# A change to a kernel

A Trainium2 kernel in Tile for eight cores. Each change is traced through the code before it is run; then its result is given, and at the end why.

## The inputs

From the reference program:

~~~python
kernel_name = 'mk_recurrent_d1_jaxref_r4_c8fdad'
~~~

The reference program's inputs, by name, type and shape, before any split over the cores:

~~~text
L0_attn_x: bfloat16 [4, 1024, 256]
L0_attn_w_qkv: bfloat16 [768, 256]
L0_attn_w_out: bfloat16 [256, 256]
L0_ffn_wqkv: bfloat16 [2, 256, 1536]
L0_ffn_q_scale: bfloat16 [2, 64]
L0_ffn_k_scale: bfloat16 [2, 64]
L0_ffn_wo: bfloat16 [2, 512, 256]
L0_ffn_ln_g: bfloat16 [2, 256]
L0_ffn_ln_b: bfloat16 [2, 256]
L0_ffn_w1: bfloat16 [2, 256, 1364]
L0_ffn_b1: bfloat16 [2, 1364]
L0_ffn_w2: bfloat16 [2, 682, 256]
L0_ffn_b2: bfloat16 [2, 256]
~~~

## The kernel

This version passes the check below. Lines that stand in the diff are not repeated here, as marked.

~~~python
import numpy as np
import ml_dtypes
from concourse import mybir
import concourse.bass as bass
BF = mybir.dt.bfloat16
F32 = mybir.dt.float32
H16 = mybir.dt.float16
A = mybir.AluOpType
F = mybir.ActivationFunctionType
NEG = -1e20
HID = 682
CH = [(0, 128), (128, 128), (256, 128), (384, 128), (512, 128), (640, 42)]
def input_shard_spec():
    return {"L0_attn_x": (("core_a", "core_b"), None, None)}
def _pack(c, dt):
    off, o, parts = {}, 0, []
    for k, v in c.items():
        off[k] = (o, v.shape[1])
        parts.append(v)
        o += v.shape[1]
    return np.concatenate(parts, 1).astype(dt), off
def _consts():
    p = np.arange(128)
    col = np.arange(128)
    j = p[:, None]
    i = col[None, :]
    prev = np.where(i <= j, 0.0, NEG)
    own = np.where(i >= j, 0.0, NEG)
    c = {"ident": np.eye(128)}
    perm = np.zeros((128, 256))
    for sw in range(2):
        for hh in range(2):
            for cc in range(4):
                for s in range(2):
                    for f in range(8):
# ... lines 36 to 51 stand in the diff
        w = np.zeros((128, 128))
        for cc in range(4):
            g[32 * cc + 16, 8 * (4 * k + cc) + 7] = 1.0
            b[8 * (4 * k + cc):8 * (4 * k + cc) + 8, 32 * cc:32 * cc + 16] = 1.0
            hl = (cc % 2) * 4 + 2 * (k % 2) + cc // 2
            for d in range(16):
                w[hl * 16 + d, 32 * cc + d] = 1.0
        c[f"gden{k}"] = g
        c[f"gbc{k}"] = b
        if k < 2:
            c[f"wpad{k}"] = w
    for kd in range(2):
        m = np.full((128, 256), -1.0 / 256)
        m[p, kd * 128 + p] += 1.0
        c[f"cen{kd}"] = m
    c["oct"] = (p[:, None] % 8 == np.arange(512)[None, :] // 64) * 1.0
    c["ones256"] = np.full((128, 128), 1.0 / 256)
    late = c
    t = np.arange(-128, 512)
    f = p % 32
    inv = 1.0 / 10000.0 ** (2.0 * f / 64)
    ang = t[None, :] * inv[:, None]
# ... lines 74 to 80 stand in the diff
    def tab(t):
        ang = t[None, :] * inv8[:, None]
        return [np.cos(ang), sg[:, None] * np.sin(ang)]
    gtab, hm, sm = [], [], []
    for h in range(2):
        gtab.append(np.concatenate(tab(np.arange(512)) + tab(np.arange(-512, 0) if h else np.arange(512, 1024)), 1))
        hm.append(np.concatenate([prev if h else np.full((128, 128), NEG), own, prev, own], 1))
        gm = (((p % 32) // 8)[:, None] == np.arange(4)[None, :]) * 1.0
        one = lambda v: np.full((128, 1), v)
        sm.append(np.concatenate([one(float(h)), gm, one(1e-5), one(-30.0), one(15 * np.log(2.0)), one(-15.0),
                                  one(15 * np.log(2.0) + np.log(16.0)), one(0.0), np.zeros((128, 5))], 1))
    bf = ml_dtypes.bfloat16
    return (_pack(early, bf), _pack(late, bf), _pack(tl, np.float16), np.concatenate(gtab, 0).astype(np.float16),
# ... lines 94 to 100 stand in the diff
    tl_d = nc.inline_tensor(tl, name="ctab")
    gt_d = nc.inline_tensor(gtab, name="cgtab")
    hm_d = nc.inline_tensor(hm, name="chmask")
    sm_d = nc.inline_tensor(sm, name="csmall")
    x = ins["L0_attn_x"][0]
    out = outs[0].rearrange("b l d -> (b l) d")
    groups = [list(range(8))]
    from contextlib import ExitStack
    es = ExitStack()
    sb = es.enter_context(tc.sbuf_pool(name="sb", bufs=1))
    wk = es.enter_context(tc.sbuf_pool(name="wk", bufs=2)); w0 = es.enter_context(tc.sbuf_pool(name="w0", bufs=1))
# ... lines 112 to 120 stand in the diff
        return pM.tile(list(shape), dt, name=name, tag="mm")
    S.preload_act_table_set("natural_log_exp_and_others")
    pid = nc.partition_id()
    half = pid % 2
    es.enter_context(nc.allow_non_contiguous_dma("tiny parameter vectors"))
    ld = nc.sync.dma_start
    xt = sb.tile([128, 8, 256], BF, name="xt")
    ld(out=xt[:, 4:8, :], in_=x[bass.ds(half * 512, 512), :].rearrange("(a p) d -> p a d", p=128))
    ld(out=xt[:, 0:4, :], in_=x[bass.ds(512 - half * 512, 512), :].rearrange("(a p) d -> p a d", p=128))
    sm_t = sb.tile([128, 16], F32, name="smt")
    ld(out=sm_t[:], in_=sm_d[bass.ds(half * 128, 128), :])
    ce = sb.tile([128, early.shape[1]], BF, name="ce")
    ld(out=ce[:], in_=early_d[:, :])
    wqkv, wvl, wo, w1, w2 = [], [], [], [], []
    def load_qkv(l):
        t = p4.tile([128, 2, 1024], BF, name=f"wqkr{l}", tag="k4")
        ld(out=t[:], in_=ins["L0_ffn_wqkv"][l].rearrange("(k p) e -> p k e", p=128)[:, :, 0:1024])
        wqkv.append(t)
        t = sb.tile([128, 2, 512], BF, name=f"wv{l}")
        ld(out=t[:], in_=ins["L0_ffn_wqkv"][l].rearrange("(k p) e -> p k e", p=128)[:, :, 1024:1536])
        wvl.append(t)
    def load_ffn(l):
        t = sb.tile([128, 4, 256], BF, name=f"wo{l}")
        ld(out=t[:], in_=ins["L0_ffn_wo"][l].rearrange("(k p) e -> p k e", p=128))
        wo.append(t)
        t = sb.tile([128, 2, 2 * HID], BF, name=f"w1{l}")
        ld(out=t[:], in_=ins["L0_ffn_w1"][l].rearrange("(k p) e -> p k e", p=128))
        w1.append(t)
        t = sb.tile([128, 6, 256], BF, name=f"w2{l}")
        ld(out=t[:, 0:5, :], in_=ins["L0_ffn_w2"][l][0:640].rearrange("(k p) e -> p k e", p=128))
        ld(out=t[0:42, 5, :], in_=ins["L0_ffn_w2"][l][640:682])
        w2.append(t)
    load_qkv(0)
    qs32 = sb.tile([32, 2, 2, 2], BF, name="qs32")
    ld(out=qs32[:, 0], in_=ins["L0_ffn_q_scale"].rearrange("l (s f) -> f l s", f=32))
    ld(out=qs32[:, 1], in_=ins["L0_ffn_k_scale"].rearrange("l (s f) -> f l s", f=32))
    ct = sb.tile([128, tl.shape[1]], H16, name="ct")
    ld(out=ct[:], in_=tl_d[:, :])
# ... lines 159 to 165 stand in the diff
    hm_t = sb.tile([128, 512], BF, name="hmt")
    ld(out=hm_t[:], in_=hm_d[bass.ds(half * 128, 128), :])
    load_ffn(0)
    lgb = sb.tile([128, 2, 2, 2], BF, name="lgb")
    ld(out=lgb[:, 0], in_=ins["L0_ffn_ln_g"].rearrange("l (k p) -> p l k", p=128))
    ld(out=lgb[:, 1], in_=ins["L0_ffn_ln_b"].rearrange("l (k p) -> p l k", p=128))
    b1t = sb.tile([128, 4, 6], BF, name="b1t")
    b1v = ins["L0_ffn_b1"].rearrange("l (a h) -> (l a) h", a=2)
    for a in range(4):
        ld(out=b1t[:, a, 0:5], in_=b1v[a, 0:640].rearrange("(k p) -> p k", p=128))
    ld(out=b1t[0:42, :, 5], in_=b1v[:, 640:682].rearrange("a p -> p a"))
    b2t = sb.tile([128, 2, 2], BF, name="b2t")
    ld(out=b2t[:], in_=ins["L0_ffn_b2"].rearrange("l (k p) -> p l k", p=128))
    load_qkv(1)
    load_ffn(1)
    wos = sb.tile([128, 2, 256], BF, name="wos")
    ld(out=wos[:], in_=ins["L0_attn_w_out"].rearrange("(a p) d -> p a d", p=128))
    b2r = sb.tile([1, 256], BF, name="b2r")
    ld(out=b2r[:], in_=ins["L0_ffn_b2"][1:2, :])
    hflag = sm_t[:, 0:1]
    eps, cg, cln, cl, clk = (sm_t[:, k:k + 1] for k in (5, 6, 7, 8, 9))
    def C(n):
        for tt, of in ((ce, eoff), (cl_t, loff), (ct, toff)):
            if n in of:
                o, w = of[n]
# ... lines 191 to 213 stand in the diff
            V.bn_aggr(mv[:, a, :], st[:, a, :])
        S.activation(rs[:, sl], mv[:, sl, 1], F.Ln, bias=eps)
        S.activation(rs[:, sl], rs[:, sl], F.Exp, scale=-0.5)
        for a in range(4 * hb, 4 * hb + 4):
            V.tensor_scalar(out=xn[:, a, :], in0=xt[:, a, :], scalar1=mv[:, a, 0:1], scalar2=rs[:, a:a + 1],
                            op0=A.subtract, op1=A.mult)
        for kd in range(2):
# ... lines 221 to 258 stand in the diff
            cc.wait_inc(recv, 16, acquire=[ev[:]])
# ... lines 260 to 384 stand in the diff
            for pr in range(4):
# ... lines 386 to 391 stand in the diff
        for o in range(2):
# ... lines 393 to 400 stand in the diff
        lv = w0.tile([128, 512], F32, name="lv", tag="f3")
# ... lines 402 to 540 stand in the diff
    with tc.collective(replica_groups=groups, shared_outs=[e[:] for e in evs], sems=4) as cc:
        for t in range(4):
            p = mm("fp", (128, 256))
            for ci, (c0, cw) in enumerate(CH):
                T.matmul(p[:], ht[0:cw, ci, t * 128:t * 128 + 128], w2[1][0:cw, ci, :], start=(ci == 0), stop=False)
# ... lines 546 to 555 stand in the diff
            cc.wait_inc(cc.sems[t], 16, acquire=[evs[t][:]])
    for t in range(4):
        nc.sync.dma_start(out=ov[t], in_=evs[t][:])
    es.close()
~~~

## The check

Each version is built for the chip and then run in the instruction-level simulator with its race detector on. The run must end, and the outputs must be finite and agree with the reference within bounds. A version can fail by a data race, a semaphore race, a deadlock, NaN or inf, wrong values, a read of memory that it has not written, or a refusal by the build. The simulator fills memory that was never written with NaN and refuses most reads of bytes that still belong to an earlier tile. Tile gives a tile its slot at its first write; tiles of one tag take their slots in the order in which the code first writes them, while other ready work may be reordered; a deadlock over slots is found when the kernel is built.

## Change 1, to the kernel above

~~~diff
--- before.py
+++ after.py
@@ -36,16 +36,12 @@
                         perm[hh * 64 + cc * 16 + s * 8 + f, sw * 128 + hh * 64 + (s ^ sw) * 32 + cc * 8 + f] = 1.0
     c["perm"] = perm
     c["rep"] = (p[:, None] == col[None, :] % 32) * 1.0
-    for hg in range(2):
-        c[f"ssq{hg}"] = (col[None, :] // 16 == 4 * hg + p[:, None] // 32) * 1.0
-        c[f"kone{hg}"] = (np.arange(8)[None, :] == 4 * hg + p[:, None] // 32) * 1.0
-        c[f"bcq{hg}"] = (p[:, None] == 16 * (4 * hg + col[None, :] // 32)) * 1.0
+    for qk in range(2):
+        for hg in range(2):
+            c[f"ssq{qk}{hg}"] = (col[None, :] // 8 == 8 * qk + 4 * hg + p[:, None] // 32) * 1.0
+            c[f"bc{qk}{hg}"] = (p[:, None] == 8 * (8 * qk + 4 * hg + col[None, :] // 32)) * 1.0
     early = c
     c = {"mask": np.concatenate([prev, own, prev, own], 1)}
-    for e in range(2):
-        c[f"den{e}"] = np.broadcast_to((np.arange(32)[None, :] // 16 == e) * 1.0, (128, 32))
-    for q in range(4):
-        c[f"bcd{q}"] = (p[:, None] == 16 * (2 * q + col[None, :] // 64)) * 1.0
     for k in range(4):
         g = np.zeros((128, 135))
         b = np.zeros((128, 128))
@@ -74,7 +70,7 @@
     base = (2.0 * f + 0.4 * 64) / (1.4 * 64)
     sc = base[:, None] ** ((t[None, :] - 192) / 64.0)
     tl = {"lqc": (8.0 * np.cos(ang) * sc)[:, 128:], "lqs": (8.0 * np.sin(ang) * sc)[:, 128:],
-          "lkc": np.cos(ang) / sc / 16.0, "lks": np.sin(ang) / sc / 16.0}
+          "lkc": np.cos(ang) / sc, "lks": np.sin(ang) / sc}
     f8 = p % 8
     inv8 = 1.0 / 10000.0 ** (f8 / 8.0)
     sg = np.where((p // 32) % 2 == 1, 1.0, -1.0)
@@ -94,7 +90,17 @@
             np.concatenate(hm, 0).astype(bf), np.concatenate(sm, 0).astype(np.float32))
 def kernel(tc, ins, outs):
     nc = tc.nc
-    V, S, G, T = nc.vector, nc.scalar, nc.gpsimd, nc.tensor
+    class Ordered:
+        def __init__(self, eng):
+            self.eng = eng
+        def __getattr__(self, name):
+            f = getattr(self.eng, name)
+            def call(*a, **k):
+                r = f(*a, **k)
+                tc.keep_in_program_order(r)
+                return r
+            return call
+    V, S, G, T = Ordered(nc.vector), Ordered(nc.scalar), Ordered(nc.gpsimd), Ordered(nc.tensor)
     (early, eoff), (late, loff), (tl, toff), gtab, hm, sm = _consts()
     early_d = nc.inline_tensor(early, name="cearly")
     late_d = nc.inline_tensor(late, name="clate")
@@ -112,9 +118,7 @@
     pp = es.enter_context(tc.sbuf_pool(name="pp", bufs=4))
     p4 = es.enter_context(tc.sbuf_pool(name="p4", bufs=4))
     gk = es.enter_context(tc.sbuf_pool(name="gk", bufs=2))
-    gp = es.enter_context(tc.sbuf_pool(name="gp", bufs=4))
     pS = es.enter_context(tc.psum_pool(name="pS", bufs=2))
-    pG = es.enter_context(tc.psum_pool(name="pG", bufs=2))
     pA = es.enter_context(tc.psum_pool(name="pA", bufs=1))
     pM = es.enter_context(tc.psum_pool(name="pM", bufs=3))
     def mm(name="mm", shape=(128, 512), dt=F32):
@@ -159,7 +163,7 @@
     wg = ins["L0_attn_w_qkv"]
     wst = p4.tile([128, 6, 256], BF, name="wst", tag="k4")
     ld(out=wst[:], in_=wg.rearrange("(a p) d -> p a d", p=128))
-    gt_t = sb.tile([128, 2048], H16, name="gtt")
+    gt_t = sb.tile([128, 2048], H16, name="gtt", tag="gs")
     ld(out=gt_t[:], in_=gt_d[bass.ds(half * 128, 128), :])
     cl_t = sb.tile([128, late.shape[1]], BF, name="clt")
     ld(out=cl_t[:], in_=late_d[:, :])
@@ -191,23 +195,31 @@
                 return tt[:, o:o + w]
     ident = C("ident")
     wqkp = []
-    def permute_qk(l, eng):
+    def permute_qk(l, engs):
         t = sb.tile([128, 2, 2, 4, 128], BF, name=f"wqkp{l}")
         for qk in range(2):
             for kd in range(2):
                 for s in range(2):
-                    eng.tensor_copy(t[:, kd, qk].rearrange("p (hg s) (c f) -> p s hg c f", s=2, f=32)[:, s],
-                                    wqkv[l][:, kd, qk * 512:qk * 512 + 512].rearrange("p (hg c s f) -> p s hg c f", c=4, s=2, f=32)[:, s])
+                    engs[qk].tensor_copy(t[:, kd, qk].rearrange("p (hg s) (c f) -> p s hg c f", s=2, f=32)[:, s],
+                                         wqkv[l][:, kd, qk * 512:qk * 512 + 512].rearrange("p (hg c s f) -> p s hg c f", c=4, s=2, f=32)[:, s])
         wqkp.append(t)
+    def ecopy(eng, out_, in_):
+        if eng is S:
+            S.activation(out_, in_, F.Copy)
+        else:
+            eng.tensor_copy(out_, in_)
     st = sb.tile([128, 8, 6], F32, name="st")
     mv = sb.tile([128, 8, 2], F32, name="mv")
     rs = sb.tile([128, 8], F32, name="rs")
-    nmr = sb.tile([128, 8], F32, name="nmr")
     xn = p4.tile([128, 8, 256], H16, name="xn", tag="k4")
-    xnT = sb.tile([128, 2, 1024], H16, name="xnT")
+    xnT = sb.tile([128, 2, 1024], H16, name="xnT", tag="xg")
     identh = sb.tile([128, 128], H16, name="identh")
-    V.tensor_copy(identh[:], ident)
-    for hb in (1, 0):
+    vt = sb.tile([128, 5, 8, 66], H16, name="vt")
+    gV = sb.tile([128, 8, 16, 32], H16, name="gV")
+    G.memset(vt[:, :, :, 64:66], 1.0)
+    G.memset(gV[:], 1.0)
+    XF0 = sb.tile([128, 2, 642], H16, name="XF0")
+    def norm_in(hb):
         sl = slice(4 * hb, 4 * hb + 4)
         for a in range(4 * hb, 4 * hb + 4):
             V.bn_stats(st[:, a, :], xt[:, a, :])
@@ -221,38 +233,39 @@
             pt = mm("xtp", (128, 512), H16)
             for a in range(4):
                 T.transpose(pt[:, a * 128:a * 128 + 128], xn[:, 4 * hb + a, kd * 128:kd * 128 + 128], identh[:])
-            V.tensor_copy(xnT[:, kd, 512 * hb:512 * hb + 512], pt[:])
-    XF = sb.tile([128, 2, 642], H16, name="XF0")
-    V.tensor_copy(XF[:, :, 129:641], xnT[:, :, 512:1024])
-    V.tensor_scalar(out=XF[:, :, 0:129], in0=xnT[:, :, 383:512], scalar1=hflag, scalar2=None, op0=A.mult)
-    permute_qk(0, V)
+            ecopy((S, V)[kd], xnT[:, kd, 512 * hb:512 * hb + 512], pt[:])
+            if hb:
+                G.tensor_copy(XF0[:, kd, 129:641], xnT[:, kd, 512:1024])
+            else:
+                V.tensor_scalar(out=XF0[:, kd, 0:129], in0=xnT[:, kd, 383:512], scalar1=hflag, scalar2=None, op0=A.mult)
+    V.tensor_copy(identh[:], ident)
+    norm_in(1)
+    norm_in(0)
+    permute_qk(0, (V, G))
     rp = mm("repp", (128, 8))
     T.matmul(rp[:], C("rep")[0:32], qs32[:].rearrange("p a b c -> p (a b c)"), start=True, stop=True)
     qskf = sb.tile([128, 2, 2, 2], F32, name="qskf")
     V.tensor_copy(qskf[:].rearrange("p a b c -> p (a b c)"), rp[:])
     qskn = sb.tile([128, 2, 2, 2], F32, name="qskn")
     V.tensor_scalar(out=qskn[:], in0=qskf[:], scalar1=-1.0, scalar2=None, op0=A.mult)
-    qtab, ktab = [], []
-    def prep(l):
-        res = []
-        for qk, (cn, sn, w_) in enumerate((("lqc", "lqs", 512), ("lkc", "lks", 640))):
-            tb = sb.tile([128, 4, w_], H16, name=f"tab{l}{qk}", tag=f"tab{qk}")
-            s1, s2, n2 = qskf[:, qk, l, 0:1], qskf[:, qk, l, 1:2], qskn[:, qk, l, 1:2]
-            for k, (src, sc) in enumerate(((cn, s1), (sn, n2), (cn, s2), (sn, s1))):
-                V.tensor_scalar(out=tb[:, k, :], in0=C(src), scalar1=sc, scalar2=None, op0=A.mult)
-            res.append(tb)
-        qtab.append(res[0])
-        ktab.append(res[1])
-    prep(0)
+    tabs_l = {}
+    def prep(l, qk):
+        cn, sn, w_ = (("lqc", "lqs", 512), ("lkc", "lks", 640))[qk]
+        tb = sb.tile([128, 4, w_], H16, name=f"tab{l}{qk}", tag=f"tab{qk}")
+        s1, s2, n2 = qskf[:, qk, l, 0:1], qskf[:, qk, l, 1:2], qskn[:, qk, l, 1:2]
+        for k, (src, sc) in enumerate(((cn, s1), (sn, n2), (cn, s2), (sn, s1))):
+            V.tensor_scalar(out=tb[:, k, :], in0=C(src), scalar1=sc, scalar2=None, op0=A.mult)
+        tabs_l[l, qk] = tb
     lgf = sb.tile([128, 2, 2, 2], F32, name="lgf")
-    G.tensor_copy(lgf[:], lgb[:])
     b2f = sb.tile([128, 2, 2], F32, name="b2f")
-    G.tensor_copy(b2f[:], b2t[:])
     b1f = sb.tile([128, 4, 6], F32, name="b1f")
-    G.tensor_copy(b1f[:, :, 0:5], b1t[:, :, 0:5])
-    G.tensor_copy(b1f[0:42, :, 5:6], b1t[0:42, :, 5:6])
+    def small():
+        G.tensor_copy(lgf[:], lgb[:])
+        G.tensor_copy(b2f[:], b2t[:])
+        G.tensor_copy(b1f[:, :, 0:5], b1t[:, :, 0:5])
+        G.tensor_copy(b1f[0:42, :, 5:6], b1t[0:42, :, 5:6])
     def exchange(src, n, name):
-        ev = p4.tile([128, 8, n], H16, name=f"ev{name}", tag="k4" if n > 64 else f"ev{name}") if n > 64 else sb.tile([128, 8, n], H16, name=f"ev{name}")
+        ev = p4.tile([128, 8, n], H16, name=f"ev{name}", tag="k4") if n > 64 else sb.tile([128, 8, n], H16, name=f"ev{name}")
         with tc.collective(replica_groups=groups, shared_outs=[ev[:]], sems=1) as cc:
             (recv,) = cc.sems
             cc.remote_dma_broadcast_einops(ev[:], src, remote_sem=recv, repeat="R p f -> S p R f")
@@ -260,125 +273,263 @@
         return ev
     vpid = nc.vector.partition_id()
     slot = (vpid // 2) * 2
-    def layer(l, XF):
-        def wcol(kd, base, hg, s):
-            return wqkp[l][:, kd, base // 512, 2 * hg + s, :]
+    gQ = sb.tile([128, 2, 4, 512], H16, name="gQ")
+    gK = sb.tile([128, 2, 1024], H16, name="gK")
+    sS = []
+    gO = sb.tile([128, 4, 512], BF, name="gO")
+    wqT = sb.tile([128, 2, 2, 2, 2, 128], BF, name="wqT")
+    wvT = sb.tile([128, 2, 256], BF, name="wvT")
+    def gproj(th, ch, qk):
+        tabs = [gt_t[:, (2 * (1 - th) + k) * 512:(2 * (1 - th) + k) * 512 + 512] for k in range(2)]
+        ts = []
+        for sw in range(2):
+            p = mm("gp2")
+            for kd in range(2):
+                T.matmul(p[:], wqT[:, kd, qk, ch, sw, :], xnT[:, kd, 512 * th:512 * th + 512], start=(kd == 0), stop=(kd == 1))
+            r = gk.tile([128, 512], H16, name=f"gr{sw}")
+            ecopy(S, r[:], p[:])
+            t = gk.tile([128, 512], H16, name=f"gt{sw}")
+            V.tensor_tensor(out=t[:], in0=r[:], in1=tabs[sw], op=A.mult)
+            ts.append(t)
+        if qk:
+            V.tensor_tensor(out=gK[:, ch, 512 * th:512 * th + 512], in0=ts[0][:], in1=ts[1][:], op=A.add)
+        else:
+            t = gk.tile([128, 512], H16, name="gq", tag="gr0")
+            V.tensor_tensor(out=t[:], in0=ts[0][:], in1=ts[1][:], op=A.add)
+            for c in range(4):
+                V.tensor_scalar(out=gQ[:, ch, c, :], in0=t[:], scalar1=sm_t[:, 1 + c:2 + c], scalar2=None, op0=A.mult)
+    def gval(a):
+        p = mm("gv")
+        for b in range(2):
+            for kd in range(2):
+                T.matmul(p[:, b * 256:b * 256 + 256], xnT[:, kd, (a + b) * 128:(a + b) * 128 + 128], wvT[:, kd, :], start=(kd == 0), stop=(kd == 1))
+        ecopy(S, gV[:, a:a + 2, :, 0:16], p[:].rearrange("p (b h d) -> p b h d", b=2, d=16))
+    def gprep():
+        for kd in range(2):
+            for qk in (1, 0):
+                pt = mm("wqp")
+                for ch in range(2):
+                    T.matmul(pt[:, ch * 256:ch * 256 + 256], wst[:, 2 * qk + ch, kd * 128:kd * 128 + 128], C("perm"), start=True, stop=True)
+                ecopy(S, wqT[:, kd, qk].rearrange("p a b c -> p (a b c)"), pt[:])
+            pt = mm("wvp", (128, 256), BF)
+            for a in range(2):
+                T.transpose(pt[:, a * 128:a * 128 + 128], wst[:, 4 + a, kd * 128:kd * 128 + 128], ident)
+            ecopy(S, wvT[:, kd, :], pt[:])
+    def gstream():
+        units = [(g, m, cc) for g in range(4) for m in (4, 5, 6, 7, 0, 1, 2, 3) for cc in range(2)]
+        av, prev = None, None
+        def finish_unit(av, u, P):
+            g, m, cc = u
+            for hh in range(2):
+                pos = 2 * cc + hh
+                head = (g // 2) * 8 + hh * 4 + 2 * (g % 2) + cc
+                T.matmul(av[32 * pos:32 * pos + 32, :], gV[:, m, head, :], P[:, hh, :], start=(m == 4), stop=(m == 3), tile_position=(0, 32 * pos))
+            if m == 3 and cc == 1:
+                V.tensor_copy(gO[:, g, :], av[:])
+        avs = {}
+        for u in units:
+            g, m, cc = u
+            ch, c = g // 2, 2 * (g % 2) + cc
+            sps = pS.tile([128, 2, 512], F32, name="gSp", tag="S")
+            for hh in range(2):
+                rows = slice(64 * hh, 64 * hh + 64)
+                T.matmul(sps[:, hh, :], gK[rows, ch, m * 128:m * 128 + 128], gQ[rows, ch, c, :], start=True, stop=True)
+            P = pp.tile([128, 2, 512], BF, name="gP", tag="P")
+            S.activation(P[:], sps[:], F.Exp, scale=0.25, bias=cg)
+            if prev is not None:
+                finish_unit(avs[prev[0][0]], *prev)
+            if g not in avs:
+                avs[g] = pA.tile([128, 512], F32, name="gav", tag="gav")
+            prev = (u, P)
+            yield
+        finish_unit(avs[3], *prev)
+        woN = sb.tile([128, 2, 256], BF, name="woN")
+        pt = mm("woT", (128, 2, 256), BF)
+        for ch in range(2):
+            for a in range(2):
+                T.transpose(pt[:, ch, a * 128:a * 128 + 128], wos[:, a, ch * 128:ch * 128 + 128], ident)
+        V.tensor_copy(woN[:], pt[:])
+        woT = sb.tile([128, 4, 256], BF, name="woT")
+        for ch in range(2):
+            pt = mm("woP")
+            for g in range(2):
+                T.matmul(pt[:, g * 256:g * 256 + 256], C(f"wpad{g}"), woN[:, ch, :], start=True, stop=True)
+            V.tensor_copy(woT[:, 2 * ch:2 * ch + 2, :].rearrange("p a b -> p (a b)"), pt[:])
+        yield
+        dn = pA.tile([128, 64], F32, name="gdn", tag="gav")
+        for g in range(4):
+            for j in range(8):
+                T.matmul(dn[:], C(f"gden{g}")[:, 7 - j:135 - j], gO[:, g, 64 * j:64 * j + 64], start=(g == 0 and j == 0), stop=(g == 3 and j == 7))
+        grd = sb.tile([128, 64], F32, name="grd")
+        V.reciprocal(grd[:], dn[:])
+        grb = sb.tile([128, 8, 64], BF, name="grb")
+        V.tensor_tensor(out=grb[:], in0=C("oct").rearrange("p (j t) -> p j t", j=8), in1=grd[:].unsqueeze(1).to_broadcast([128, 8, 64]), op=A.mult)
+        yield
+        gOn = sb.tile([128, 4, 512], H16, name="gOn", tag="xg")
+        for g in range(4):
+            bp = mm("gbp")
+            T.matmul(bp[:], C(f"gbc{g}"), grb[:].rearrange("p j t -> p (j t)"), start=True, stop=True)
+            V.tensor_tensor(out=gOn[:, g, :], in0=gO[:, g, :], in1=bp[:], op=A.mult)
+            if g == 1:
+                yield
+        yield
+        sS.append(sb.tile([128, 4, 256], F32, name="sS", tag="gs"))
+        for t in range(4):
+            p = mm("sp", (128, 256))
+            for g in range(4):
+                T.matmul(p[:], gOn[:, g, t * 128:t * 128 + 128], woT[:, g, :], start=(g == 0), stop=(g == 3))
+            V.tensor_copy(sS[0][:, t, :], p[:])
+            if t % 2:
+                yield
+    stream = gstream()
+    def fill(n):
+        for _ in range(n):
+            next(stream, None)
+    def layer(l, XF, plan):
+        def wcol(qk, hg, s):
+            return lambda kd: wqkp[l][:, kd, qk, 2 * hg + s, :]
+        e1 = S if l == 0 else V
         qr = w0.tile([128, 4, 512], H16, name="qr", tag="tA")
         kr = w0.tile([128, 4, 640], H16, name="kr", tag="tB")
-        vt = w0.tile([128, 5, 512], H16, name="vt")
-        for ci in range(4):
-            hg, s = ci // 2, ci % 2
-            p = mm("qp")
-            for kd in range(2):
-                T.matmul(p[:], wcol(kd, 0, hg, s), XF[:, kd, 129 - kd:641 - kd], start=(kd == 0), stop=(kd == 1))
-            nc.any.tensor_copy(qr[:, ci, :], p[:])
-        for ci in range(4):
-            hg, s = ci // 2, ci % 2
-            p = mm("kp")
-            for kd in range(2):
-                T.matmul(p[:], wcol(kd, 512, hg, s), XF[:, kd, 129 - kd:641 - kd], start=(kd == 0), stop=(kd == 1))
-            nc.any.tensor_copy(kr[:, ci, 128:640], p[:])
+        q2 = w0.tile([128, 4, 512], BF, name="q2", tag="tC")
+        k2 = w0.tile([128, 4, 640], BF, name="k2", tag="tE")
+        for qk in (1, 0):
+            for ci in range(4):
+                p = mm("qp")
+                w = wcol(qk, ci // 2, ci % 2)
+                for kd in range(2):
+                    T.matmul(p[:], w(kd), XF[:, kd, 129 - kd:641 - kd], start=(kd == 0), stop=(kd == 1))
+                if qk:
+                    ecopy(S if ci % 2 else V, kr[:, ci, 128:640], p[:])
+                    G.tensor_tensor(out=k2[:, ci, 128:640], in0=kr[:, ci, 128:640], in1=kr[:, ci, 128:640], op=A.mult)
+                else:
+                    ecopy(S if ci % 2 else V, qr[:, ci, :], p[:])
+                    V.tensor_tensor(out=q2[:, ci, :], in0=qr[:, ci, :], in1=qr[:, ci, :], op=A.mult)
+                if ci % 2:
+                    fill(plan.get("proj", 0))
+        if l == 0:
+            norm_in_rest()
         ph = mm("khp")
         for ci in range(4):
-            hg, s = ci // 2, ci % 2
+            w = wcol(1, ci // 2, ci % 2)
             for kd in range(2):
-                T.matmul(ph[:, ci * 128:ci * 128 + 128], wcol(kd, 512, hg, s), XF[:, kd, 1 - kd:129 - kd], start=(kd == 0), stop=(kd == 1))
-        V.tensor_copy(kr[:, :, 0:128], ph[:].rearrange("p (c t) -> p c t", c=4))
-        q2 = w0.tile([128, 4, 512], BF, name="q2", tag="tC")
-        k2 = w0.tile([128, 4, 640], BF, name="k2", tag="tE")
+                T.matmul(ph[:, ci * 128:ci * 128 + 128], w(kd), XF[:, kd, 1 - kd:129 - kd], start=(kd == 0), stop=(kd == 1))
+        ecopy(S, kr[:, :, 0:128], ph[:].rearrange("p (c t) -> p c t", c=4))
+        V.tensor_tensor(out=k2[:, :, 0:128], in0=kr[:, :, 0:128], in1=kr[:, :, 0:128], op=A.mult)
+        sq = w0.tile([128, 640], F32, name="sq", tag="f3")
+        rq = w0.tile([128, 2, 640], BF, name="rq")
+        sp = mm("ssqp")
+        for n, (qk, ci) in enumerate([(1, c) for c in range(4)] + [(0, c) for c in range(4)]):
+            T.matmul(sp[:], C(f"ssq{qk}{ci // 2}"), k2[:, ci, 128:640] if qk else q2[:, ci, :], start=(n == 0), stop=(n == 7))
+        V.tensor_scalar(out=sq[:, 128:640], in0=sp[:], scalar1=1e-24, scalar2=None, op0=A.max)
+        sp2 = mm("ssqh", (128, 128))
         for ci in range(4):
-            G.tensor_tensor(out=q2[:, ci, :], in0=qr[:, ci, :], in1=qr[:, ci, :], op=A.mult)
-        for ci in range(4):
-            G.tensor_tensor(out=k2[:, ci, :], in0=kr[:, ci, :], in1=kr[:, ci, :], op=A.mult)
-        sp = mm("ssqp")
-        for ci in range(4):
-            T.matmul(sp[:], C(f"ssq{ci // 2}"), q2[:, ci, :], start=(ci == 0), stop=(ci == 3))
-        sq = w0.tile([128, 512], F32, name="sq", tag="f3")
-        V.tensor_scalar(out=sq[:], in0=sp[:], scalar1=1e-24, scalar2=None, op0=A.max)
+            T.matmul(sp2[:], C(f"ssq1{ci // 2}"), k2[:, ci, 0:128], start=(ci == 0), stop=(ci == 3))
+        V.tensor_scalar(out=sq[:, 0:128], in0=sp2[:], scalar1=1e-24, scalar2=None, op0=A.max)
         S.activation(sq[:], sq[:], F.Ln, scale=2.0 ** 30)
-        rq = w0.tile([128, 512], H16, name="rq")
-        S.activation(rq[:], sq[:], F.Exp, scale=-0.5, bias=cln)
-        kp = mm("kssp", (128, 40))
+        S.activation(sq[:], sq[:], F.Exp, scale=-0.5, bias=cln)
+        V.tensor_copy(rq[:, 0], sq[:])
+        V.tensor_tensor(out=rq[:, 1], in0=sq[:], in1=rq[:, 0], op=A.subtract)
         for b in range(5):
-            for ci in range(4):
-                T.matmul(kp[:, b * 8:b * 8 + 8], k2[:, ci, b * 128:b * 128 + 128], C(f"kone{ci // 2}"), start=(ci == 0), stop=(ci == 3))
-        rk = w0.tile([128, 40], F32, name="rk")
-        V.tensor_scalar(out=rk[:], in0=kp[:], scalar1=1e-24, scalar2=None, op0=A.max)
-        S.activation(rk[:], rk[:], F.Ln, scale=2.0 ** 30)
-        S.activation(rk[:], rk[:], F.Exp, scale=-0.5, bias=clk)
-        Q = w0.tile([128, 4, 512], H16, name="Q")
-        K = w0.tile([128, 4, 640], H16, name="K")
-        for hg in range(2):
+            p = mm("vp")
+            for kd in range(2):
+                T.matmul(p[:], XF[:, kd, 1 - kd + 128 * b:129 - kd + 128 * b], wvl[l][:, kd, :], start=(kd == 0), stop=(kd == 1))
+            ecopy(S if b % 2 == 0 or l == 0 else V, vt[:, b, :, 0:64], p[:].rearrange("p (h d) -> p h d", d=64))
+            if b % 2:
+                fill(plan.get("norm", 0))
+        if l == 0:
+            prep(0, 1)
+            prep(0, 0)
+        Q = w0.tile([128, 4, 512], H16, name="Q", tag="tQ")
+        K = w0.tile([128, 4, 640], H16, name="K", tag="tK")
+        def rope(hg):
+            kn = wk.tile([128, 2, 640], H16, name="kn")
+            qn = wk.tile([128, 2, 512], H16, name="qn")
+            bk = mm("rkb")
+            for k in range(2):
+                T.matmul(bk[:], C(f"bc1{hg}"), rq[:, k, 128:640], start=(k == 0), stop=(k == 1))
+            bh = mm("rkh", (128, 128))
+            for k in range(2):
+                T.matmul(bh[:], C(f"bc1{hg}"), rq[:, k, 0:128], start=(k == 0), stop=(k == 1))
+            for s in range(2):
+                V.tensor_tensor(out=kn[:, s, 128:640], in0=kr[:, 2 * hg + s, 128:640], in1=bk[:], op=A.mult)
+            V.tensor_tensor(out=kn[:, :, 0:128], in0=kr[:, 2 * hg:2 * hg + 2, 0:128], in1=bh[:].unsqueeze(1).to_broadcast([128, 2, 128]), op=A.mult)
+            bp = mm("rqb")
+            for k in range(2):
+                T.matmul(bp[:], C(f"bc0{hg}"), rq[:, k, 128:640], start=(k == 0), stop=(k == 1))
             for s in range(2):
                 t1 = wk.tile([128, 640], H16, name="t3")
                 t2 = wk.tile([128, 640], H16, name="t4")
-                V.tensor_tensor(out=t1[:], in0=kr[:, 2 * hg + s, :], in1=ktab[l][:, 2 * s, :], op=A.mult)
-                V.tensor_tensor(out=t2[:], in0=kr[:, 2 * hg + 1 - s, :], in1=ktab[l][:, 2 * s + 1, :], op=A.mult)
+                V.tensor_tensor(out=t1[:], in0=kn[:, s, :], in1=tabs_l[l, 1][:, 2 * s, :], op=A.mult)
+                V.tensor_tensor(out=t2[:], in0=kn[:, 1 - s, :], in1=tabs_l[l, 1][:, 2 * s + 1, :], op=A.mult)
                 G.tensor_tensor(out=K[:, 2 * hg + s, :], in0=t1[:], in1=t2[:], op=A.add)
-            bp = mm("rqb")
-            T.matmul(bp[:], C(f"bcq{hg}"), rq[:], start=True, stop=True)
-            qn = wk.tile([128, 2, 512], H16, name="qn")
             for s in range(2):
                 V.tensor_tensor(out=qn[:, s, :], in0=qr[:, 2 * hg + s, :], in1=bp[:], op=A.mult)
             for s in range(2):
                 t1 = wk.tile([128, 512], H16, name="t1")
                 t2 = wk.tile([128, 512], H16, name="t2")
-                V.tensor_tensor(out=t1[:], in0=qn[:, s, :], in1=qtab[l][:, 2 * s, :], op=A.mult)
-                V.tensor_tensor(out=t2[:], in0=qn[:, 1 - s, :], in1=qtab[l][:, 2 * s + 1, :], op=A.mult)
+                V.tensor_tensor(out=t1[:], in0=qn[:, s, :], in1=tabs_l[l, 0][:, 2 * s, :], op=A.mult)
+                V.tensor_tensor(out=t2[:], in0=qn[:, 1 - s, :], in1=tabs_l[l, 0][:, 2 * s + 1, :], op=A.mult)
                 V.tensor_tensor(out=Q[:, 2 * hg + s, :], in0=t1[:], in1=t2[:], op=A.add)
-        for b in range(5):
-            p = mm("vp")
-            for kd in range(2):
-                T.matmul(p[:], XF[:, kd, 1 - kd + 128 * b:129 - kd + 128 * b], wvl[l][:, kd, :], start=(kd == 0), stop=(kd == 1))
-            nc.any.tensor_copy(vt[:, b, :], p[:])
-        O = w0.tile([128, 4, 512], BF, name="O", tag="tC")
-        dn = mm("dn")
-        for pr in range(4):
-            av = mm("av")
-            for qh in range(2):
-                Ps = []
-                sps = []
-                for e in range(2):
-                    sp = pS.tile([128, 4, 128], F32, name="Sp", tag="S")
-                    T.matmul(sp[:].rearrange("p a b -> p (a b)"), ident, hm_t[:] if qh == 0 else C("mask"), start=True, stop=False)
-                    sps.append(sp)
-                segs = ((2 * qh, 0, 1, 0), (2 * qh + 1, 1, 2, 0), (2 * qh + 2, 3, 1, 1))
-                for s in range(2):
-                    for si, (kb, o, n, c0) in enumerate(segs):
-                        for e in range(2):
-                            h = 2 * pr + e
-                            hg, c = h // 4, h % 4
-                            rows = slice(32 * c, 32 * c + 32)
-                            q0 = 256 * qh + 128 * c0
-                            T.matmul(sps[e][:, o:o + n, :], K[rows, 2 * hg + s, kb * 128:kb * 128 + 128],
-                                     Q[rows, 2 * hg + s, q0:q0 + 128 * n], start=False, stop=(s == 1 and si == 2))
-                for e in range(2):
-                    h = 2 * pr + e
-                    P = pp.tile([128, 4, 128], BF, name="P", tag="P")
-                    for kb, o, n, c0 in segs:
-                        S.activation(P[:, o:o + n, :], sps[e][:, o:o + n, :], F.Exp, scale=rk[:, kb * 8 + h:kb * 8 + h + 1], bias=cl)
-                    Ps.append(P)
-                cs = 256 * qh
-                order = (segs[1], segs[0], segs[2])
-                for si, (kb, o, n, c0) in enumerate(order):
-                    c1 = cs + 128 * c0
+        On = w0.tile([128, 4, 512], H16, name="On", tag="tC")
+        rdl = sb.tile([128, 8, 4], F32, name=f"rdl{l}")
+        ots = {}
+        def scores(pr, qh):
+            sp = pS.tile([128, 2, 4, 128], F32, name="Sp", tag="S")
+            for e in range(2):
+                T.matmul(sp[:, e].rearrange("p a b -> p (a b)"), ident, hm_t[:] if qh == 0 else C("mask"), start=True, stop=False)
+            segs = ((2 * qh, 0, 1, 0), (2 * qh + 1, 1, 2, 0), (2 * qh + 2, 3, 1, 1))
+            for s in range(2):
+                for si, (kb, o, n, c0) in enumerate(segs):
                     for e in range(2):
                         h = 2 * pr + e
-                        T.matmul(av[64 * e:64 * e + 64, c1:c1 + 128 * n], vt[:, kb, 64 * h:64 * h + 64], Ps[e][:, o:o + n, :],
-                                 start=(si == 0), stop=(si == 2))
-                    for e in range(2):
-                        T.matmul(dn[32 * pr:32 * pr + 32, c1:c1 + 128 * n], C(f"den{e}"), Ps[e][:, o:o + n, :],
-                                 start=(si == 0 and e == 0), stop=(si == 2 and e == 1), tile_position=(0, 32 * pr))
-            nc.any.tensor_copy(O[:, pr, :], av[:])
-        rd = w0.tile([128, 512], F32, name="rd", tag="f3")
-        rdb = w0.tile([128, 512], BF, name="rdb")
-        S.activation(rd[:], dn[:], F.Ln)
-        S.activation(rdb[:], rd[:], F.Exp, scale=-1.0)
-        On = w0.tile([128, 4, 512], H16, name="On", tag="tA")
-        for pr in range(4):
-            bp = mm("rdp")
-            T.matmul(bp[:], C(f"bcd{pr}"), rdb[:], start=True, stop=True)
-            V.tensor_tensor(out=On[:, pr, :], in0=O[:, pr, :], in1=bp[:], op=A.mult)
+                        hg, c = h // 4, h % 4
+                        rows = slice(32 * c, 32 * c + 32)
+                        q0 = 256 * qh + 128 * c0
+                        T.matmul(sp[:, e, o:o + n, :], K[rows, 2 * hg + s, kb * 128:kb * 128 + 128],
+                                 Q[rows, 2 * hg + s, q0:q0 + 128 * n], start=False, stop=(s == 1 and si == 2))
+            P = pp.tile([128, 2, 4, 128], BF, name="P", tag="P")
+            S.activation(P[:], sp[:], F.Exp, bias=cl)
+            return P
+        def values(pr, qh, P):
+            ot = mm("ot", (128, 2, 2, 65))
+            for e in range(2):
+                h = 2 * pr + e
+                for qb in range(2):
+                    for i in range(2):
+                        T.matmul(ot[:, qb, e, :], P[:, e, 2 * qb + i, :], vt[:, 2 * qh + qb + i, h, 0:65], start=(i == 0), stop=(i == 1))
+            rd = rdl[:, 2 * pr + qh, :].rearrange("p (a b) -> p a b", a=2)
+            V.reciprocal(rd, ot[:, :, :, 64])
+            on = wk.tile([128, 2, 2, 64], H16, name="on")
+            V.tensor_tensor(out=on[:], in0=ot[:, :, :, 0:64], in1=rd.unsqueeze(3).to_broadcast([128, 2, 2, 64]), op=A.mult)
+            return on
+        def turn(pr, qh, on):
+            if qh == 0:
+                ots[pr] = mm("oT", (128, 512), H16)
+            for qb in range(2):
+                T.transpose(ots[pr][:, (2 * qh + qb) * 128:(2 * qh + qb) * 128 + 128], on[:, qb].rearrange("p a b -> p (a b)"), identh[:])
+            if qh == 1:
+                V.tensor_copy(On[:, pr, :], ots[pr][:])
+        rope(0)
+        fill(plan.get("rope", 0))
+        steps = [(pr, qh) for pr in range(4) for qh in range(2)]
+        pend = []
+        for i in range(len(steps) + 2):
+            if i < len(steps):
+                P = scores(*steps[i])
+            if 0 <= i - 1 < len(steps):
+                pend.append(values(*steps[i - 1], Pp))
+            if 0 <= i - 2 < len(steps):
+                turn(*steps[i - 2], pend[i - 2])
+            Pp = P
+            if i == 1:
+                rope(1)
+            fill(plan.get("att", 0))
+            if i == 5 and l == 0:
+                permute_qk(1, (G, G))
+                prep(1, 1)
+                prep(1, 0)
+                small()
         XA = w0.tile([128, 2, 514], H16, name="XA")
         for o in (1, 0):
             p = mm("wop")
@@ -386,6 +537,7 @@
                 T.matmul(p[:], wo[l][:, pr, o * 128:o * 128 + 128], On[:, pr, :], start=(pr == 0), stop=(pr == 3))
             V.tensor_tensor(out=XA[:, o, 1:513], in0=p[:], in1=XF[:, o, 129:641], op=A.add)
         ev = exchange(XA[:, 1, 505:513], 8, f"a{l}")
+        fill(plan.get("xa", 0))
         V.tensor_scalar(out=XA[:, 1, 0:1], in0=ev[:, bass.ds(slot, 1), 7], scalar1=hflag, scalar2=None, op0=A.mult)
         hc = w0.tile([128, 2, 512], H16, name="hc")
         h2 = w0.tile([128, 2, 512], BF, name="h2", tag="tE")
@@ -393,8 +545,8 @@
             p = mm("cp")
             for kd in range(2):
                 T.matmul(p[:], C(f"cen{kd}")[:, o * 128:o * 128 + 128], XA[:, kd, 1 - kd:513 - kd], start=(kd == 0), stop=(kd == 1))
-            V.tensor_copy(hc[:, o, :], p[:])
-            S.activation(h2[:, o, :], p[:], F.Square)
+            ecopy(S, hc[:, o, :], p[:])
+            V.tensor_tensor(out=h2[:, o, :], in0=hc[:, o, :], in1=hc[:, o, :], op=A.mult)
         p = mm("varp")
         for o in range(2):
             T.matmul(p[:], C("ones256"), h2[:, o, :], start=(o == 0), stop=(o == 1))
@@ -402,139 +554,63 @@
         rst = w0.tile([128, 512], H16, name="rst")
         S.activation(lv[:], p[:], F.Ln, bias=eps)
         S.activation(rst[:], lv[:], F.Exp, scale=-0.5)
-        hn = w0.tile([128, 2, 512], H16, name="hn")
+        fill(plan.get("ln", 0))
+        hn = w0.tile([128, 2, 512], H16, name="hn", tag="tQ")
         for o in range(2):
             V.tensor_tensor(out=hn[:, o, :], in0=hc[:, o, :], in1=rst[:], op=A.mult)
             V.tensor_scalar(out=hn[:, o, :], in0=hn[:, o, :], scalar1=lgf[:, 0, l, o:o + 1], scalar2=lgf[:, 1, l, o:o + 1],
                             op0=A.mult, op1=A.add)
         ht = w0.tile([128, 6, 512], BF, name="ht", tag="tB")
+        gl = w0.tile([128, 6, 512], BF, name="gl", tag="tK")
+        for c2 in range(3):
+            pg = pS.tile([128, 2, 512], F32, name="pg", tag="S")
+            for k in range(2):
+                ci = 2 * c2 + k
+                c0, cw = CH[ci]
+                for kd in range(2):
+                    T.matmul(pg[0:cw, k, :], w1[l][:, kd, HID + c0:HID + c0 + cw], hn[:, kd, :], start=(kd == 0), stop=(kd == 1))
+                S.activation(gl[0:cw, ci, :], pg[0:cw, k, :], F.Gelu, bias=b1f[0:cw, 2 * l + 1, ci:ci + 1])
+        S.preload_act_table_set("natural_log_exp_and_others")
         for ci, (c0, cw) in enumerate(CH):
-            pg = mm("gp")
-            for kd in range(2):
-                T.matmul(pg[0:cw], w1[l][:, kd, HID + c0:HID + c0 + cw], hn[:, kd, :], start=(kd == 0), stop=(kd == 1))
-            gl = wk.tile([128, 512], BF, name="gl")
-            S.activation(gl[0:cw], pg[0:cw], F.Gelu, bias=b1f[0:cw, 2 * l + 1, ci:ci + 1])
             pa = mm("ap")
             for kd in range(2):
                 T.matmul(pa[0:cw], w1[l][:, kd, c0:c0 + cw], hn[:, kd, :], start=(kd == 0), stop=(kd == 1))
-            V.scalar_tensor_tensor(out=ht[0:cw, ci, :], in0=pa[0:cw], scalar=b1f[0:cw, 2 * l, ci:ci + 1], in1=gl[0:cw],
+            V.scalar_tensor_tensor(out=ht[0:cw, ci, :], in0=pa[0:cw], scalar=b1f[0:cw, 2 * l, ci:ci + 1], in1=gl[0:cw, ci, :],
                                    op0=A.add, op1=A.mult)
+            if ci % 2:
+                fill(plan.get("ffn", 0))
         if l == 1:
             return XA, ht
-        S.preload_act_table_set("natural_log_exp_and_others")
         XN = sb.tile([128, 2, 642], H16, name="XF1")
         for o in range(2):
             p = mm("w2p")
             for ci, (c0, cw) in enumerate(CH):
                 T.matmul(p[:], w2[l][0:cw, ci, o * 128:o * 128 + 128], ht[0:cw, ci, :], start=(ci == 0), stop=(ci == 5))
             V.scalar_tensor_tensor(out=XN[:, o, 129:641], in0=p[:], scalar=b2f[:, l, o:o + 1], in1=XA[:, o, 1:513], op0=A.add, op1=A.add)
+            fill(plan.get("w2", 0))
         xs = sb.tile([128, 2, 129], H16, name="xs")
         V.tensor_copy(xs[:], XN[:, :, 512:641])
         ev = exchange(xs[:].rearrange("p a b -> p (a b)"), 258, "x")
         V.tensor_scalar(out=XN[:, :, 0:129], in0=ev[:, bass.ds(slot, 1), :].rearrange("p o (a b) -> p (o a) b", a=2), scalar1=hflag, scalar2=None, op0=A.mult)
         return XN
-    X1 = layer(0, XF)
-    permute_qk(1, G)
-    prep(1)
-    XA, ht = layer(1, X1)
-    def gm(name, shape=(128, 512), dt=F32):
-        return pG.tile(list(shape), dt, name=name, tag="G")
-    wqT = sb.tile([128, 2, 2, 2, 2, 128], BF, name="wqT")
-    wvT = sb.tile([128, 2, 256], BF, name="wvT")
-    for kd in range(2):
-        for qk in (1, 0):
-            pt = gm("wqp")
-            for ch in range(2):
-                T.matmul(pt[:, ch * 256:ch * 256 + 256], wst[:, 2 * qk + ch, kd * 128:kd * 128 + 128], C("perm"), start=True, stop=True)
-            V.tensor_copy(wqT[:, kd, qk].rearrange("p a b c -> p (a b c)"), pt[:])
-        pt = gm("wvp", (128, 256), BF)
-        for a in range(2):
-            T.transpose(pt[:, a * 128:a * 128 + 128], wst[:, 4 + a, kd * 128:kd * 128 + 128], ident)
-        V.tensor_copy(wvT[:, kd, :], pt[:])
-    gQ = sb.tile([128, 2, 4, 512], H16, name="gQ")
-    gK = sb.tile([128, 2, 1024], H16, name="gK")
-    gV = sb.tile([128, 8, 16, 32], H16, name="gV")
-    G.memset(gV[:], 1.0)
-    for th in (1, 0):
-        tabs = [gt_t[:, (2 * (1 - th) + k) * 512:(2 * (1 - th) + k) * 512 + 512] for k in range(2)]
+    def norm_in_rest():
+        gprep()
         for ch in range(2):
-            for qk in ((1, 0) if th else (1,)):
-                ts = []
-                for sw in range(2):
-                    p = gm("gp2")
-                    for kd in range(2):
-                        T.matmul(p[:], wqT[:, kd, qk, ch, sw, :], xnT[:, kd, 512 * th:512 * th + 512], start=(kd == 0), stop=(kd == 1))
-                    t = gk.tile([128, 512], H16, name=f"gt{sw}")
-                    V.tensor_tensor(out=t[:], in0=p[:], in1=tabs[sw], op=A.mult)
-                    ts.append(t)
-                if qk:
-                    V.tensor_tensor(out=gK[:, ch, 512 * th:512 * th + 512], in0=ts[0][:], in1=ts[1][:], op=A.add)
-                else:
-                    t = gk.tile([128, 512], H16, name="gq", tag="gt0")
-                    V.tensor_tensor(out=t[:], in0=ts[0][:], in1=ts[1][:], op=A.add)
-                    for c in range(4):
-                        V.tensor_scalar(out=gQ[:, ch, c, :], in0=t[:], scalar1=sm_t[:, 1 + c:2 + c], scalar2=None, op0=A.mult)
-        for a in range(4 * th, 4 * th + 4, 2):
-            p = gm("gv")
-            for b in range(2):
-                for kd in range(2):
-                    T.matmul(p[:, b * 256:b * 256 + 256], xnT[:, kd, (a + b) * 128:(a + b) * 128 + 128], wvT[:, kd, :], start=(kd == 0), stop=(kd == 1))
-            V.tensor_copy(gV[:, a:a + 2, :, 0:16], p[:].rearrange("p (b h d) -> p b h d", b=2, d=16))
-    gO = sb.tile([128, 4, 512], BF, name="gO")
-    for g in range(4):
-        ch = g // 2
-        av = pA.tile([128, 512], F32, name="gav", tag="gav")
-        for mi, m in enumerate((4, 5, 6, 7, 0, 1, 2, 3)):
-            Ps = []
-            for cc in range(2):
-                c = 2 * (g % 2) + cc
-                sps = [gm("gSp") for _ in range(2)]
-                for hh in range(2):
-                    rows = slice(64 * hh, 64 * hh + 64)
-                    T.matmul(sps[hh][:], gK[rows, ch, m * 128:m * 128 + 128], gQ[rows, ch, c, :], start=True, stop=True)
-                for hh in range(2):
-                    P = gp.tile([128, 512], BF, name="gP", tag="gP")
-                    S.activation(P[:], sps[hh][:], F.Exp, scale=0.25, bias=cg)
-                    Ps.append(P)
-            for cc in range(2):
-                for hh in range(2):
-                    pos = 2 * cc + hh
-                    head = ch * 8 + hh * 4 + 2 * (g % 2) + cc
-                    T.matmul(av[32 * pos:32 * pos + 32, :], gV[:, m, head, :], Ps[pos][:], start=(mi == 0), stop=(mi == 7), tile_position=(0, 32 * pos))
-        V.tensor_copy(gO[:, g, :], av[:])
-    woN = sb.tile([128, 2, 256], BF, name="woN")
-    pt = gm("woT", (128, 2, 256), BF)
-    for ch in range(2):
-        for a in range(2):
-            T.transpose(pt[:, ch, a * 128:a * 128 + 128], wos[:, a, ch * 128:ch * 128 + 128], ident)
-    V.tensor_copy(woN[:], pt[:])
-    woT = sb.tile([128, 4, 256], BF, name="woT")
-    for ch in range(2):
-        pt = gm("woP")
-        for g in range(2):
-            T.matmul(pt[:, g * 256:g * 256 + 256], C(f"wpad{g}"), woN[:, ch, :], start=True, stop=True)
-        V.tensor_copy(woT[:, 2 * ch:2 * ch + 2, :].rearrange("p a b -> p (a b)"), pt[:])
-    dn = pA.tile([128, 64], F32, name="gdn", tag="gav")
-    for g in range(4):
-        for j in range(8):
-            T.matmul(dn[:], C(f"gden{g}")[:, 7 - j:135 - j], gO[:, g, 64 * j:64 * j + 64], start=(g == 0 and j == 0), stop=(g == 3 and j == 7))
-    grd = sb.tile([128, 64], F32, name="grd")
-    V.reciprocal(grd[:], dn[:])
-    grb = sb.tile([128, 8, 64], BF, name="grb")
-    V.tensor_tensor(out=grb[:], in0=C("oct").rearrange("p (j t) -> p j t", j=8), in1=grd[:].unsqueeze(1).to_broadcast([128, 8, 64]), op=A.mult)
-    gOn = sb.tile([128, 4, 512], H16, name="gOn")
-    for g in range(4):
-        bp = gm("gbp")
-        T.matmul(bp[:], C(f"gbc{g}"), grb[:].rearrange("p j t -> p (j t)"), start=True, stop=True)
-        V.tensor_tensor(out=gOn[:, g, :], in0=gO[:, g, :], in1=bp[:], op=A.mult)
-    sS = sb.tile([128, 4, 256], F32, name="sS")
-    for t in range(4):
-        p = gm("sp", (128, 256))
-        for g in range(4):
-            T.matmul(p[:], gOn[:, g, t * 128:t * 128 + 128], woT[:, g, :], start=(g == 0), stop=(g == 3))
-        V.tensor_copy(sS[:, t, :], p[:])
+            for qk in (1, 0):
+                gproj(1, ch, qk)
+            if ch == 0:
+                for a in (4, 6):
+                    gval(a)
+        for ch in range(2):
+            gproj(0, ch, 1)
+        for a in (0, 2):
+            gval(a)
+    X1 = layer(0, XF0, {"norm": 1, "rope": 4, "att": 1, "xa": 3, "ln": 1, "ffn": 2, "w2": 1})
+    XA, ht = layer(1, X1, {"proj": 1, "norm": 1, "rope": 4, "att": 1, "xa": 3, "ln": 1, "ffn": 2})
+    for _ in stream:
+        pass
     ones1 = sb.tile([1, 128], BF, name="ones1")
-    V.memset(ones1[:], 1.0)
+    G.memset(ones1[:], 1.0)
     fin = sb.tile([128, 4, 256], BF, name="fin")
     evs = [p4.tile([128, 8, 256], BF, name=f"every{t}", tag="k4") for t in range(4)]
     ov = out.rearrange("(r t p) d -> t p r d", r=8, t=4)
@@ -546,10 +622,10 @@
             T.matmul(p[:], ones1[:], b2r[:], start=False, stop=False)
             for o in range(2):
                 T.matmul(p[:, o * 128:o * 128 + 128], XA[:, o, 1 + t * 128:129 + t * 128], identh[:], start=False, stop=(o == 1))
-            gs = wk.tile([128, 256], F32, name="gs", tag="gl")
+            gs = wk.tile([128, 256], F32, name="gs", tag="t1")
             S.activation(gs[:], p[:], F.Silu)
             pr_ = wk.tile([128, 256], F32, name="pr_", tag="t2")
-            V.tensor_tensor(out=pr_[:], in0=gs[:], in1=sS[:, t, :], op=A.mult)
+            V.tensor_tensor(out=pr_[:], in0=gs[:], in1=sS[0][:, t, :], op=A.mult)
             V.tensor_tensor(out=fin[:, t, :], in0=pr_[:], in1=xt[:, 4 + t, :], op=A.add)
             cc.remote_dma_broadcast_einops(evs[t][:], fin[:, t, :], remote_sem=cc.sems[t], repeat="R p f -> S p R f")
         for t in range(4):
~~~

### Trace

1. Hunks in order.
- Constants: `ssq`/`bc` per `qk` and `hg`; `kone`, `den`, `bcd` go; `lkc`, `lks` lose `/ 16.0`.
- `Ordered` wraps the four engines.
- Pools `gp`, `pG` go.
- `gt_t` takes tag "gs", `xnT` tag "xg".
- `permute_qk` uses two engines; `ecopy`, `norm_in`, early `vt`/`gV` memsets; XF0 written per `kd`.
- `prep` is split; `small` is deferred.
- Global attention becomes a generator advanced by `fill`.
- `layer`: K normalised in `rope`; scores two banks per tile; values token-major with a ones column; `turn`; `gl` for all six chunks.
- Ending: `norm_in_rest`, tags t1/t2, `sS[0]`.

2. PSUM. `pS` holds [128,2,512] F32 tiles, 4 KiB or two banks each, two slots: 4 banks. `pA` 1, `pM` 3. The sum is 8, exactly the eight available.

3. SBUF, in bytes per partition, padding to 32.
- Inputs and constants in `sb`: xt 4096, smt 64, ce 1536 columns 3072, wv 4096, wo 4096, w1 10912, w2 6144, qs32 32, ct 4608, gs 4096, clt 2972 columns 5952, hmt 1024, lgb/b1t/b2t 128, wos 1024, b2r 512: 49856.
- Next: wqkp 8192, st/mv/rs 288, xg 4096, identh 256, vt 5280, gV 8192, XF0 2592, qsk 64, tabs 9216, lgf/b2f/b1f 160, eva 256: running 88448.
- Next: gQ 8192, gK 4096, gO 4096, wqT 4096, wvT 1024, woN 1024, woT 2048, grd 256, grb 1024, rdl 256, XF1 2592, xs 544, ones1 256, fin 2048: 120000.
- `wk`: (1280+1280+1024+1024+2560+2048+512)×2 = 19456. `w0`: tA 4096, tB 6144, tC 4096, tE 5120, f3 2560, rq 2560, tQ 4096, tK 6144, XA 2080, hc 2048, rst 1024 = 39968. `pp` 8192, `p4` 4×4128 = 16512, `gk` 8192.
- Total 212320. The Trainium skill's SBUF page leaves about 208 KiB, 212992. It fits by 672 bytes; a small hidden reservation would matter, so a residue of doubt stays.

4. Does program order deadlock on slots? It does not if each slot is freed by code earlier than its next claim.
- "k4", four slots: first writes are wqkr0, wst, wqkr1, xn, then evx, then four `every`. wqkr0 is read last by `permute_qk(0, (V, G))`, before evx. wst ends in `gprep`, xn in `norm_in(0)`, wqkr1 in `permute_qk(1, (G, G))` at i=5, evx at the end of layer 0. All precede `evs`.
- "xg": xnT is last read in `norm_in_rest`; gOn comes in the stream tail. "gs": gt_t is last read in `gproj`; sS later. Both pairs are 4096 bytes each.
- "tab1"/"tab0": layer 1's prep at i=5 follows `rope(1)` at i=1, the last reader.
- w0: q2→On, k2→h2, Q→hn, K→gl, kr→ht, sq→lv; each earlier tile's last read stands before the later first write.

5. Rotating tiles in the attention loop. At i=0 scores writes P0. At i=1 it writes P1, values reads P0, writes on0; `rope(1)` takes bk, bh, bp, three mm slots, with ot0 already consumed by code before. At i=2: P2; values takes ot1; on1 while on0 lives (two slots); `turn(0,0)` opens ots[0]. At i=3 ots[0] and ot2 occupy two of three mm slots. At i=9 only `turn(3,1)` runs; `Pp = P` is stale but unread. Live "P" tiles: P(i), P(i-1), the stream's previous gP and one new gP: four at most. No claim depends on a later release.

6. Stream. First unit (0,4,0) issues scores and Exp, opens avs[0]. Unit 2 finishes unit 1 into positions 0 and 1 with start at m==4. At (1,4,0), `finish_unit(avs[0], ...)` for (0,3,1) stops and copies gO[:,0] before avs[1] is written in the sole "gav" slot. Starts clear bits per bank and quadrant, and each `pos` is its own quadrant, so no group clears another's. Fills: layer 0 gives 2+4+10+3+1+6+2 = 28, layer 1 gives 4+2+4+10+3+1+6 = 30; 58 of 64 units, and `for _ in stream` drains the rest. sS is therefore appended before `sS[0]`. The first fill (norm, b=1) follows `norm_in_rest()`, which writes gK, gQ, gV.

7. Are two row tiles ever in one bank? In scores, `sp[:, e, ...]` gives each e one bank and one c. In the stream, `sps[:, hh, :]` separates the two 64-row halves by bank. The tensor-engine hazard for row tiles is not met.

8. Normalisation. `ssq{qk}{hg}` puts head n of q in rows 8n, k in 64+8n: all 128 rows filled over eight matmuls. The halo sums k alone; q rows are 0, clamped to 1e-24, and `bc1` gives them zero weight with finite values (about 1e12). `bc{qk}{hg}` picks row 8·(8qk+4hg+col//32), consistent. `cln` restores 2^15, so sq is 1/norm. Removing `/ 16.0` goes with removing the `ln 16` in `clk`, and Exp has scale 1. lkc's peak is about 0.286^-4.98 ≈ 510, inside fp16, with kn at most 1. For half 0, the halo kr is 0, so kn is 0, not NaN.

9. Values. P block 2qb+i is the key block 2qh+qb+i: block 0 has kb 2qh, blocks 1 and 2 kb 2qh+1, block 3 kb 2qh+2, matching `vt[:, 2 * qh + qb + i, h, 0:65]`. Column 64 was written by `G.memset(vt[:, :, :, 64:66], 1.0)`; V never covers it. ot is 1040 bytes, one bank; each two-matmul group closes before the next start, and cleared bits do not erase data. `turn` puts e·64+d on partitions, as wo's rows expect.

10. Operand rules and first writers. GpSimd works on SBUF only: XF0 copy, k2 from kr, K sums, permutes. V's two-input ops have at most one PSUM input each, as in kn, qn, on, gOn. identh is written before `norm_in(1)`. XF0 columns 0..128 and 129..640 are both written before the projections read 128:640. lgf, b1f, b2f are written at i==5 of layer 0, before the norm and FFN. gl rows 0:42 of chunk 5 are the only ones read. `norm_in_rest` is defined before layer 0 is called.

11. Exchange: the fill after it needs no `ev`; the V read of `ev` stands later on V, after independent work, so peers wait on nothing it holds. The internals of `tc.keep_in_program_order`, for instance on the result of `preload_act_table_set`, are not shown, and the Trainium skill does not say.

12. Weighing: no fault was found. The riskiest new access is the read of `ot[:, :, :, 64]` through vt's ones column, closed by the G memset of 64:66. The remaining risk is the 672-byte margin and program-order wiring. The forecast is that the version passes.

Verdict before the run: it passes the check (chance of passing: 77 in 100).

### Result

The version passed the check.

## Why change 1 passed

A near version produced NaN or inf:

~~~text
concourse.bass_interp.WorkerFailure: Worker process crashed during simulation: 1 (exit code 1), 2 (exit code 1), 3 (exit code 1), 4 (exit code 1), 5 (exit code 1), 6 (exit code 1), 7 (exit code 1), 8 (exit code 1)
Worker 1 raised bass_rust.NonfiniteError: rq_483 has 16384 nonfinite elements, 100%
(The other workers' errors are in this exception's `raised`, and on stderr.)
~~~

From that version to this one:

~~~diff
--- before.py
+++ after.py
@@ -418,5 +418,5 @@
         V.tensor_tensor(out=k2[:, :, 0:128], in0=kr[:, :, 0:128], in1=kr[:, :, 0:128], op=A.mult)
         sq = w0.tile([128, 640], F32, name="sq", tag="f3")
-        rq = w0.tile([128, 640], H16, name="rq")
+        rq = w0.tile([128, 2, 640], BF, name="rq")
         sp = mm("ssqp")
         for n, (qk, ci) in enumerate([(1, c) for c in range(4)] + [(0, c) for c in range(4)]):
@@ -428,5 +428,7 @@
         V.tensor_scalar(out=sq[:, 0:128], in0=sp2[:], scalar1=1e-24, scalar2=None, op0=A.max)
         S.activation(sq[:], sq[:], F.Ln, scale=2.0 ** 30)
-        S.activation(rq[:], sq[:], F.Exp, scale=-0.5, bias=cln)
+        S.activation(sq[:], sq[:], F.Exp, scale=-0.5, bias=cln)
+        V.tensor_copy(rq[:, 0], sq[:])
+        V.tensor_tensor(out=rq[:, 1], in0=sq[:], in1=rq[:, 0], op=A.subtract)
         for b in range(5):
             p = mm("vp")
@@ -445,12 +447,15 @@
             qn = wk.tile([128, 2, 512], H16, name="qn")
             bk = mm("rkb")
-            T.matmul(bk[:], C(f"bc1{hg}"), rq[:, 128:640], start=True, stop=True)
+            for k in range(2):
+                T.matmul(bk[:], C(f"bc1{hg}"), rq[:, k, 128:640], start=(k == 0), stop=(k == 1))
             bh = mm("rkh", (128, 128))
-            T.matmul(bh[:], C(f"bc1{hg}"), rq[:, 0:128], start=True, stop=True)
+            for k in range(2):
+                T.matmul(bh[:], C(f"bc1{hg}"), rq[:, k, 0:128], start=(k == 0), stop=(k == 1))
             for s in range(2):
                 V.tensor_tensor(out=kn[:, s, 128:640], in0=kr[:, 2 * hg + s, 128:640], in1=bk[:], op=A.mult)
             V.tensor_tensor(out=kn[:, :, 0:128], in0=kr[:, 2 * hg:2 * hg + 2, 0:128], in1=bh[:].unsqueeze(1).to_broadcast([128, 2, 128]), op=A.mult)
             bp = mm("rqb")
-            T.matmul(bp[:], C(f"bc0{hg}"), rq[:, 128:640], start=True, stop=True)
+            for k in range(2):
+                T.matmul(bp[:], C(f"bc0{hg}"), rq[:, k, 128:640], start=(k == 0), stop=(k == 1))
             for s in range(2):
                 t1 = wk.tile([128, 640], H16, name="t3")
~~~

The easiest place to break is the reciprocal norm on the halo. `sp2` sums keys only, so its q rows are 0. On a half-0 core `hflag` also zeroes the halo keys. All 128 rows of `sq[:, 0:128]` are then clamped to 1e-24, and `bias=cln`, 15·ln 2, cancels `scale=2.0 ** 30`, so Exp yields about 1e12.

The near version wrote that straight into an `H16` tile, whose largest finite value, 65504, is plain fp16 arithmetic. Its message, `rq_483 has 16384 nonfinite elements, 100%`, counts 128×128, the size of `rq[:, 0:128]`. The access is likely the read by the `bh` matmul (the message names no instruction), and 100% fits a half-0 core.

Here Exp stays in F32 `sq`. `rq = w0.tile([128, 2, 640], BF, name="rq")` holds the rounded value and the residual, both finite in bf16. Two matmuls per broadcast add them back, so precision is kept. The q rows get zero weight and half-0 keys give 0·1e12 = 0.

The earlier kernel was protected because its fp16 `rq` covered only the 512 own q columns with every row filled, while key factors stayed in F32 `rk`. The deciding rule, that an intermediate must fit its dtype's range, comes from the code and the message. Chip: not run.

The trace in hindsight. The forecast was right. Step 8 decided it: "zero weight with finite values (about 1e12)" and "kn is 0, not NaN" are correct, though it never named the bf16 type that keeps 1e12 finite, and step 12 ranked the ones column of `vt` as riskier.

Step 3 is false under its own 32-byte padding: "w1 10912" should be 10944 (two tiles of 5456, each padded to 5472). The total is then 212352 and the margin about 500, not "672 bytes". Step 8 speaks of "removing the `ln 16` in `clk`", but `one(15 * np.log(2.0) + np.log(16.0))` still stands in `sm`; the diff removes only the use of `clk`.

The pass settles the doubt over space. Step 11 left `tc.keep_in_program_order` unseen, and the result settles that wiring for the simulator.

To carry over. When a per-query reciprocal norm is widened to cover halo or unused rows, work out its value at the clamp and compare it with the range of the tile it is stored in, even where a zero weight follows.
